# Finer-grained context and first-weight loads at the start, and the last output chunk split between the Vector and GpSimd engines at the end

A Trainium2 kernel in raw Bass, reviewed for correctness before it was run.

## The reference

~~~python
import numpy as np
import jax
import jax.numpy as jnp
def _softmax(x, axis=-1):
    return jax.nn.softmax(x, axis=axis)
def _gelu(x):
    return jax.nn.gelu(x, approximate=True)
def _silu(x):
    return jax.nn.silu(x)
def _sigmoid(x):
    return jax.nn.sigmoid(x)
def _layernorm(x, axis=-1, eps=1e-05):
    m = jnp.mean(x, axis=axis, keepdims=True)
    v = jnp.var(x, axis=axis, keepdims=True)
    return (x - m) / jnp.sqrt(v + eps)
def _scatter_add(tgt, idx, src, axis=0):
    return tgt.at[idx].add(src)
def _segment_sum(src, seg, n):
    return jax.ops.segment_sum(src, seg, n)
kernel_name = 'mk_flamingo_gated_d1_seqx_r4_ab7b42'
def setup_inputs(seed: int=0):
    np.random.seed(seed)
    _w = jnp.asarray
    def _rec_inputs():
        import jax
        import jax.numpy as jnp
        _rk = jax.random.key(seed)
        x = -0.0003929 + 0.9999 * jax.random.normal(jax.random.fold_in(_rk, 1), (4, 512, 1024), jnp.float32)
        _lenS = 512 - jax.random.randint(jax.random.fold_in(_rk, 7), (4,), 0, max(1, 512 // 4) + 1, jnp.int32)
        _lenS2 = 64 - jax.random.randint(jax.random.fold_in(_rk, 8), (4,), 0, max(1, 64 // 4) + 1, jnp.int32)
        _ctx_4096P = jax.random.normal(jax.random.fold_in(_rk, 11), (4, 16, 1024), jnp.float32)
        _ctx_4096c = jax.random.dirichlet(jax.random.fold_in(_rk, 511), 0.3 * jnp.ones((16,), jnp.float32), (4, 64))
        _ctx_4096t = jnp.einsum('bsk,bkd->bsd', _ctx_4096c, _ctx_4096P)
        _ctx_4096t = _ctx_4096t * jax.lax.rsqrt(jnp.mean(jnp.square(_ctx_4096t)) + 1e-12) * 0.953939
        ctx_4096 = 2.81802e-05 + 1.00001 * (_ctx_4096t + 0.3 * jax.random.normal(jax.random.fold_in(_rk, 611), (4, 64, 1024), jnp.float32))
        _validS = jnp.arange(512)[None, :] < _lenS[:, None]
        _validS2 = jnp.arange(64)[None, :] < _lenS2[:, None]
        _causal = jnp.tril(jnp.ones((512, 512), dtype=bool))
        mask_BxSxS2_ff0 = jnp.where(jnp.ones((4, 512, 64), dtype=bool), 0.0, -1000000000.0).astype(jnp.float32)
        _g = jax.random.normal(jax.random.fold_in(_rk, 9001), (2, 1), jnp.float32)
        _g = jnp.sign(_g) * jnp.maximum(jnp.abs(_g), 1.0) + (_g == 0) * 1.0
        g_xattn = _g[0]
        g_ffn = _g[1]
        return (x, ctx_4096, mask_BxSxS2_ff0, g_xattn, g_ffn)
    x, ctx_4096, mask_BxSxS2_ff0, g_xattn, g_ffn = _rec_inputs()
    def _L0_xattn_setup():
        import jax, jax.numpy as jnp
        import numpy as np
        B, S, D = (4, 256, 1024)
        HQ, HKV, DK, DV = (32, 8, 128, 128)
        def apply_rope(x, positions):
            d = x.shape[-1]
            inv_freq = 1.0 / 10000.0 ** (jnp.arange(0, d, 2, dtype=jnp.float32) / d)
            ang = positions.astype(jnp.float32)[:, None] * inv_freq[None, :]
            cos = jnp.cos(ang)[None, None]
            sin = jnp.sin(ang)[None, None]
            x1, x2 = (x[..., :d // 2], x[..., d // 2:])
            return jnp.concatenate([x1 * cos - x2 * sin, x2 * cos + x1 * sin], axis=-1)
        key = jax.random.key(seed)
        ks = jax.random.split(key, 8)
        return {'query': jax.random.normal(ks[0], (B, S, D), jnp.float32), 'key': jax.random.normal(ks[1], (B, S, D), jnp.float32), 'value': jax.random.normal(ks[2], (B, S, D), jnp.float32), 'mask': jnp.zeros((B, S, S), jnp.float32), 'wq': jax.random.normal(ks[3], (D, HQ * DK), jnp.float32) * 0.02, 'wk': jax.random.normal(ks[4], (D, HKV * DK), jnp.float32) * 0.02, 'wv': jax.random.normal(ks[5], (D, HKV * DV), jnp.float32) * 0.02, 'wo': jax.random.normal(ks[6], (HQ * DV, D), jnp.float32) * 0.02, 'curr_seq_pos': 0}
    _L0_xattn_all = _L0_xattn_setup()
    _L0_xattn_in = {k: v for k, v in _L0_xattn_all.items() if k in ('wq', 'wk', 'wv', 'wo')}
    del _L0_xattn_all
    def _L0_ffn_setup():
        import jax, jax.numpy as jnp
        import numpy as np
        @jax.custom_vjp
        def ste_sign(w):
            return jnp.sign(w)
        def _ste_fwd(w):
            return (jnp.sign(w), w)
        def _ste_bwd(w, g):
            mask = ((w > -1) & (w < 1)).astype(g.dtype)
            return (g * mask,)
        ste_sign.defvjp(_ste_fwd, _ste_bwd)
        key = jax.random.key(seed)
        k = jax.random.split(key, 6)
        B, S, H, O, E = (4, 512, 1024, 1024, 8)
        return {'x': jax.random.normal(k[0], (B, S, H), dtype=jnp.float32), 'weight': jax.random.normal(k[1], (O, H), dtype=jnp.float32) * 0.02, 'bias': jax.random.normal(k[2], (O,), dtype=jnp.float32) * 0.02, 'gate_w': jax.random.normal(k[3], (E, H), dtype=jnp.float32) * 0.02, 'in_channel_scale': jax.random.normal(k[4], (E, H), dtype=jnp.float32), 'out_channel_scale': jax.random.normal(k[5], (E, O), dtype=jnp.float32)}
    _L0_ffn_all = _L0_ffn_setup()
    _L0_ffn_in = {k: v for k, v in _L0_ffn_all.items() if k in ('weight', 'bias', 'gate_w', 'in_channel_scale', 'out_channel_scale')}
    del _L0_ffn_all
    return {'x': x, 'ctx_4096': ctx_4096, 'mask_BxSxS2_ff0': mask_BxSxS2_ff0, 'g_xattn': g_xattn, 'g_ffn': g_ffn, 'L0_xattn_wq': _L0_xattn_in['wq'], 'L0_xattn_wk': _L0_xattn_in['wk'], 'L0_xattn_wv': _L0_xattn_in['wv'], 'L0_xattn_wo': _L0_xattn_in['wo'], 'L0_ffn_weight': _L0_ffn_in['weight'], 'L0_ffn_bias': _L0_ffn_in['bias'], 'L0_ffn_gate_w': _L0_ffn_in['gate_w'], 'L0_ffn_in_channel_scale': _L0_ffn_in['in_channel_scale'], 'L0_ffn_out_channel_scale': _L0_ffn_in['out_channel_scale']}
def reference(x, ctx_4096, mask_BxSxS2_ff0, g_xattn, g_ffn, L0_xattn_wq, L0_xattn_wk, L0_xattn_wv, L0_xattn_wo, L0_ffn_weight, L0_ffn_bias, L0_ffn_gate_w, L0_ffn_in_channel_scale, L0_ffn_out_channel_scale):
    import jax
    import jax.numpy as jnp
    def _L0_xattn_ref(query, key, value, mask, wq, wk, wv, wo, curr_seq_pos):
        import jax, jax.numpy as jnp
        import numpy as np
        B, S, D = (4, 256, 1024)
        HQ, HKV, DK, DV = (32, 8, 128, 128)
        def apply_rope(x, positions):
            d = x.shape[-1]
            inv_freq = 1.0 / 10000.0 ** (jnp.arange(0, d, 2, dtype=jnp.float32) / d)
            ang = positions.astype(jnp.float32)[:, None] * inv_freq[None, :]
            cos = jnp.cos(ang)[None, None]
            sin = jnp.sin(ang)[None, None]
            x1, x2 = (x[..., :d // 2], x[..., d // 2:])
            return jnp.concatenate([x1 * cos - x2 * sin, x2 * cos + x1 * sin], axis=-1)
        bs, sq, _ = query.shape
        sk = key.shape[1]
        n_groups = HQ // HKV
        q = (query @ wq).reshape(bs, sq, HQ, DK).transpose(0, 2, 1, 3)
        k = (key @ wk).reshape(bs, sk, HKV, DK)
        v = (value @ wv).reshape(bs, sk, HKV, DV)
        k = jnp.repeat(k, n_groups, axis=2).transpose(0, 2, 1, 3)
        v = jnp.repeat(v, n_groups, axis=2).transpose(0, 2, 1, 3)
        scale = jnp.sqrt(jnp.float32(DK))
        pos = curr_seq_pos + jnp.arange(sq)
        q = apply_rope(q, pos)
        k = apply_rope(k, curr_seq_pos + jnp.arange(sk))
        scores = jnp.einsum('bhqd,bhkd->bhqk', q, k) / scale
        m = jax.lax.dynamic_slice(mask, (0, curr_seq_pos, 0), (bs, sq, sk))
        attn = jax.nn.softmax(scores + m[:, None, :, :], axis=-1)
        out = jnp.einsum('bhqk,bhkd->bhqd', attn, v)
        out = out.transpose(0, 2, 1, 3).reshape(bs, sq, HQ * DV)
        return out @ wo
    def _L0_ffn_ref(x, weight, bias, gate_w, in_channel_scale, out_channel_scale):
        import jax, jax.numpy as jnp
        import numpy as np
        @jax.custom_vjp
        def ste_sign(w):
            return jnp.sign(w)
        def _ste_fwd(w):
            return (jnp.sign(w), w)
        def _ste_bwd(w, g):
            mask = ((w > -1) & (w < 1)).astype(g.dtype)
            return (g * mask,)
        ste_sign.defvjp(_ste_fwd, _ste_bwd)
        B, S, H = x.shape
        xf = x.reshape(-1, H)
        router_logits = xf @ gate_w.T
        routing = jax.nn.softmax(router_logits.astype(jnp.float32), axis=1).astype(x.dtype)
        in_scale = routing @ in_channel_scale
        out_scale = routing @ out_channel_scale
        wb = ste_sign(weight)
        out = xf * in_scale @ wb.T * out_scale + bias
        return out.reshape(B, S, -1)
    x = x + jnp.tanh(g_xattn[0]) * _L0_xattn_ref(_layernorm(x, axis=-1), ctx_4096, ctx_4096, mask_BxSxS2_ff0, L0_xattn_wq, L0_xattn_wk, L0_xattn_wv, L0_xattn_wo, 0)
    x = x + jnp.tanh(g_ffn[0]) * _L0_ffn_ref(_layernorm(x, axis=-1), L0_ffn_weight, L0_ffn_bias, L0_ffn_gate_w, L0_ffn_in_channel_scale, L0_ffn_out_channel_scale)
    return x
_drawn_inputs = setup_inputs
def setup_inputs(seed=0):
    import zlib
    import numpy as np
    out = dict(_drawn_inputs(seed))
    spreads = {}
    factors = {'L0_ffn_bias': 8.0}
    for name, (base, spread) in spreads.items():
        noise = np.random.default_rng([zlib.crc32(name.encode()), seed]).standard_normal(out[name].shape)
        drawn = base * np.exp(spread * noise) if base else spread * noise
        out[name] = jnp.asarray(drawn.astype(out[name].dtype))
    for name, factor in factors.items():
        out[name] = (out[name] * factor).astype(out[name].dtype)
    return out
~~~

## The kernel before

This version passed the check below.

Parts that the change does not touch are left out, as marked.

~~~python
from contextlib import ExitStack
from dataclasses import dataclass
import concourse.bass as bass
import numpy as np
from concourse import mybir
ALU = mybir.AluOpType
ACT = mybir.ActivationFunctionType
AX = mybir.AxisListType
F32 = mybir.dt.float32
F32R = mybir.dt.float32r
P = 128
B, S, D = 4, 512, 1024
SK = 64
HQ, HKV, DK = 32, 8, 128
E = 8
EPS = 1e-5
T = B * S
KT = D // P
HP = HQ // 2
HALF = DK // 2
TT = S // P
CTX = B * SK
GP = HKV // 2
NLN = T // P
PB = 2
NH = 2
CW = D // NH
BT = 256
NB = T // BT
WO_BUFS = 2
EARLY_P = 10
BLK = 32
NBLK = S // BLK
SOFTMAX_STEPS = 7
R = 4 * E
STRIP = 32
STRIPS = P // STRIP
# ... lines 38 to 56 left out
def prepare(nc, block, sems, a, scratch, x_hi, x_lo, w_raw, w_hi, w_lo, ident):
    NU = 2 * HKV
    UNITS = NU + 2
    KH = KT // 2
    XB = 3
    KEYS_AT, VALUES_AT = 6, HKV + 6
    with ExitStack() as ctx:
        def sb(name, shape, dt=F32):
            return ctx.enter_context(nc.sbuf_tensor(name, shape, dt))
        def sem(name):
            return sems.enter_context(nc.semaphore(name))
# ... lines 68 to 81 left out
        rstd = sb("rstd", [P, 2])
        mean_rstd = sb("mean_rstd", [P, 2])
        shift = sb("shift", [P, 2])
        minus_half = sb("minus_half", [P, 1])
        minus_one = sb("minus_one", [P, 1])
        kv_ps = [ctx.enter_context(nc.psum_tensor(f"kv_ps{i}", [P, 512], F32)) for i in range(4)]
        xt_ps = [ctx.enter_context(nc.psum_tensor(f"xt_ps{i}", [P, 4, P], F32)) for i in range(4)]
        ident_in = sem("ident_in")
        tables_in = sem("tables_in")
        ctx_in = [sem(f"ctx_in{h}") for h in range(2)]
        ctx_hi_ready = sem("ctx_hi_ready")
        ctx_lo_ready = sem("ctx_lo_ready")
        w_in = [sem(f"kw_in{i}") for i in range(4)]
        w_hi_ready = sem("kw_hi_ready")
        w_lo_ready = sem("kw_lo_ready")
        kv_done = sem("kv_done")
        k_read = sem("k_read")
        k_roped = sem("k_roped")
        k_stored = sem("k_stored")
# ... lines 101 to 110 left out
        shift_ready = sem("shift_ready")
        xn_ready = sem("xn_ready")
        xt_ready = sem("xt_ready")
        x_hi_ready = sem("x_hi_ready")
        x_lo_ready = sem("x_lo_ready")
        def raw(n):
            return w_raw[:, n % 2] if n % 4 < 2 else spare_raw[:, n % 2]
        def half(h):
            return slice(h * KH, (h + 1) * KH)
        def turn_tile(pe, i):
            if i == 0:
                pe.wait_ge(ident_in, 16)
            pe.wait_ge(xn_ready, i + 1)
            wait(pe, x_lo_ready, i - 1)
            for k in range(KT):
                last = pe.transpose(xt_ps[2 * (i % 2) + k // 4][:, k % 4, :],
                                    xn[:, i % 2, k * P:(k + 1) * P], ident[:])
            last.then_inc(xt_ready, 1)
        @block.sync
        def _(sp):
            def load_unit(n):
                if n >= 4:
                    sp.wait_ge(w_lo_ready, 2 * (n - 3))
                elif n >= 2:
                    sp.wait_ge(ctx_lo_ready, 2)
                sp.dma_start(raw(n), a["wkv"][n] if n < NU else a["wq"][0, n - NU]).then_inc(w_in[n % 4], 16)
            def store_keys(gp):
                sp.wait_ge(k_roped, gp + 1)
                for c in range(2):
                    sp.dma_start(scratch["keys"][c, gp * P:(gp + 1) * P, :], k_rot[:, 2 * c, :]).then_inc(k_stored, 16)
            def store_values(g):
                sp.wait_ge(v_lo_ready, g + 1)
                for c, part in enumerate((v_hi, v_lo)):
                    sp.dma_start(scratch["values"][c, g], part[:, g % 2].bitcast(F32)).then_inc(v_stored[g % 2], 16)
            for h in range(2):
                src = a["ctx_t"].rearrange("(k p) t -> p k t", p=P)[:, half(h)]
                sp.dma_start(ctx_raw[:, half(h)], src).then_inc(ctx_in[h], 16)
                load_unit(h)
            for i in range(XB):
                sp.dma_start(x_in[:, i], a["x"][i * P:(i + 1) * P, :]).then_inc(x_in_sem[i], 16)
            for n in range(2, UNITS):
                load_unit(n)
                if n >= KEYS_AT and n % 2 == 0 and (n - KEYS_AT) // 2 < GP:
                    store_keys((n - KEYS_AT) // 2)
                if n >= VALUES_AT:
                    store_values(n - VALUES_AT)
            for g in range(UNITS - VALUES_AT, HKV):
                store_values(g)
        @block.tensor
        def _(pe):
            for n in range(NU):
                if n < NU:
                    if n >= 4 + HKV:
                        pe.wait_ge(v_lo_ready, n - 4 - HKV + 1)
                    elif n >= 4:
                        pe.wait_ge(k_read, (n - 4) // 2 + 1)
                    for h in range(2):
                        if n == 0:
                            pe.wait_ge(ctx_hi_ready, h + 1)
                            pe.wait_ge(ctx_lo_ready, h + 1)
                        pe.wait_ge(w_hi_ready, 2 * n + h + 1)
                        pe.wait_ge(w_lo_ready, 2 * n + h + 1)
                        for k in range(h * KH, (h + 1) * KH):
                            last = three(pe, kv_ps[n % 4][:, 0:CTX], w_hi[:, n % 2, k, :], w_lo[:, n % 2, k, :],
                                         ctx_hi[:, k, :], ctx_lo[:, k, :], k == 0, k == KT - 1)
                        last.then_inc(kv_done, 1)
                if 1 <= n < NU:
                    turn_tile(pe, n - 1)
        @block.scalar
        def _(act):
            def split_unit(n):
                act.wait_ge(w_in[n % 4], 16 * (n // 4 + 1))
                for h in range(2):
                    wait(act, kv_done, 2 * (n - 2) + h + 1)
                    nc.scalar.copy(w_hi[:, n % 2, half(h)], raw(n)[:, half(h)]).then_inc(w_hi_ready, 1)
            def load_x(i):
                act.wait_ge(xn_ready, i - XB + 1)
                act.dma_start(x_in[:, i % XB], a["x"][i * P:(i + 1) * P, :]).then_inc(x_in_sem[i % XB], 16)
            def normalise(i):
                act.wait_ge(shift_ready, i + 1)
                wait(act, xt_ready, i - 1)
                nc.scalar.activation(xn[:, i % 2], x_in[:, i % XB], ACT.Identity, bias=shift[:, i % 2:i % 2 + 1],
                                     scale=rstd[:, i % 2:i % 2 + 1]).then_inc(xn_ready, 1)
            def value_high(g):
                act.wait_ge(kv_done, 2 * (g + HKV) + 2)
                wait(act, v_stored[g % 2], 32 * (g // 2))
                nc.scalar.copy(v_hi[:, g % 2], kv_ps[g % 4][:, 0:CTX]).then_inc(v_hi_ready, 1)
            def turned(i):
                act.wait_ge(xt_ready, i + 1)
                for j in range(2):
                    last = nc.scalar.copy(x_hi[:, 4 * j:4 * j + 4, i * P:(i + 1) * P], xt_ps[2 * (i % 2) + j][:])
                last.then_inc(x_hi_ready, 1)
            act.dma_start(ident[:], a["ident"]).then_inc(ident_in, 16)
            act.dma_start(cos_k[:], a["cos_k"]).then_inc(tables_in, 16)
            act.dma_start(sin_k[:], a["sin_k"]).then_inc(tables_in, 16)
            for h in range(2):
                act.wait_ge(ctx_in[h], 16)
                nc.scalar.copy(ctx_hi[:, half(h)], ctx_raw[:, half(h)]).then_inc(ctx_hi_ready, 1)
                if h == 0:
                    split_unit(0)
            for n in range(NU + 2):
                if n + 1 < UNITS:
                    split_unit(n + 1)
                if n < NLN:
                    normalise(n)
                if n + XB < NLN:
                    load_x(n + XB)
                if HKV <= n - 1 < NU:
                    value_high(n - 1 - HKV)
# ... lines 220 to 222 left out
        def _(pool):
            def reciprocal_deviation(i):
                at = (slice(None), slice(i % 2, i % 2 + 1))
                pool.wait_ge(var_ready, i + 1)
                wait(pool, xn_ready, i - 1)
                nc.gpsimd.tensor_tensor(rstd[at], var_eps[at], minus_half[:], ALU.pow).then_inc(rstd_ready, 1)
                pool.wait_ge(rstd_ready, i + 1)
                nc.gpsimd.tensor_tensor(mean_rstd[at], mean_var[:, i % 2, 0:1], rstd[at], ALU.mult).then_inc(mean_rstd_ready, 1)
                pool.wait_ge(mean_rstd_ready, i + 1)
                nc.gpsimd.tensor_tensor(shift[at], mean_rstd[at], minus_one[:], ALU.mult).then_inc(shift_ready, 1)
            nc.gpsimd.memset(minus_half[:], -0.5)
            nc.gpsimd.memset(minus_one[:], -1.0).then_inc(constants_ready, 1)
            pool.wait_ge(constants_ready, 1)
            for n in range(UNITS):
                for h in range(2):
                    pool.wait_ge(w_hi_ready, 2 * n + h + 1)
                    nc.gpsimd.tensor_tensor(w_lo[:, n % 2, half(h)], raw(n)[:, half(h)], w_hi[:, n % 2, half(h)].bitcast(F32),
                                            ALU.subtract).then_inc(w_lo_ready, 1)
# ... lines 241 to 245 left out
        def _(dve):
            def statistics(i):
# ... lines 248 to 255 left out
                nc.vector.tensor_scalar(var_eps[:, i % 2:i % 2 + 1], mean_var[:, i % 2, 1:2], EPS, None,
                                        ALU.add).then_inc(var_ready, 1)
            def rotate(gp):
                k1, k2 = kv_ps[(2 * gp) % 4][:, 0:CTX], kv_ps[(2 * gp + 1) % 4][:, 0:CTX]
                dve.wait_ge(kv_done, 2 * (2 * gp + 2))
                wait(dve, k_stored, 32 * gp)
                nc.vector.tensor_tensor(k_rot[:, 0], k1, cos_k[:], ALU.mult)
                nc.vector.tensor_tensor(k_rot[:, 1], k2, sin_k[:], ALU.mult)
                nc.vector.tensor_tensor(k_rot[:, 2], k2, cos_k[:], ALU.mult)
                nc.vector.tensor_tensor(k_rot[:, 3], k1, sin_k[:], ALU.mult).then_inc(k_read, 1)
                dve.wait_ge(k_read, gp + 1)
                nc.vector.tensor_tensor(k_rot[:, 0], k_rot[:, 0], k_rot[:, 1], ALU.subtract)
                nc.vector.tensor_tensor(k_rot[:, 2], k_rot[:, 2], k_rot[:, 3], ALU.add).then_inc(k_roped, 1)
            def value_low(g):
                dve.wait_ge(v_hi_ready, g + 1)
                wait(dve, v_stored[g % 2], 32 * (g // 2))
                nc.vector.tensor_tensor(v_lo[:, g % 2], kv_ps[g % 4][:, 0:CTX], v_hi[:, g % 2].bitcast(F32),
                                        ALU.subtract).then_inc(v_lo_ready, 1)
            def turned_low(i):
                dve.wait_ge(x_hi_ready, i + 1)
                for j in range(2):
                    at = (slice(None), slice(4 * j, 4 * j + 4), slice(i * P, (i + 1) * P))
                    last = nc.vector.tensor_tensor(x_lo[at], xt_ps[2 * (i % 2) + j][:], x_hi[at].bitcast(F32), ALU.subtract)
                last.then_inc(x_lo_ready, 1)
            for h in range(2):
                dve.wait_ge(ctx_hi_ready, h + 1)
                nc.vector.tensor_tensor(ctx_lo[:, half(h)], ctx_raw[:, half(h)], ctx_hi[:, half(h)].bitcast(F32),
                                        ALU.subtract).then_inc(ctx_lo_ready, 1)
            statistics(0)
            dve.wait_ge(tables_in, 32)
            for n in range(NU + 2):
                if n + 1 < NLN:
                    statistics(n + 1)
                if 0 <= n - 1 < HKV and (n - 1) % 2 == 1:
                    rotate((n - 1) // 2)
                if HKV <= n - 1 < NU:
# ... lines 292 to 298 left out
def attend_and_finish(nc, block, prepared, a, scratch, until_heads, x_hi, x_lo, w_raw, w_hi, w_lo, ident, out):
    VW_BUFS = 4
    NACC = TT
    PAIRS = B // PB
    ROUNDS = PAIRS * NH
    PHASES = ROUNDS * PB
    LAST = PHASES - 1
    SHORT_VW = {4: 0, 8: 1, 12: 2}
    FIRST_WO = {5: 11, 6: 12, 7: 13, 8: 14, 9: 15, 11: 16, 12: 17, 14: 18, 15: 19}
    LONG_WO = {0: 8, 1: 9, 2: 10, 3: 11, 4: 12, 5: 13, 6: 14, 7: 15, 8: 16, 9: 17, 11: 18, 13: 19}
    SHORT_WO = {4: 20, 8: 21, 12: 22, 14: 23}
    THREE_PLACES = 22
    P_LAG = 4
    NT = BT // P
    NC = NT * 2
    HW = D // 2
    NW = 4
    STEPS = NC * KT
    STEPS_G = 2 * B
    HEAD_STEPS = HKV * STEPS_G
    LAST_G = HKV - 1
    with ExitStack() as ctx:
        def sem(name):
            return ctx.enter_context(nc.semaphore(name))
        with ExitStack() as heads:
            def sb(name, shape, dt=F32):
                return heads.enter_context(nc.sbuf_tensor(name, shape, dt))
# ... lines 326 to 346 left out
        def sb(name, shape, dt=F32):
            return ctx.enter_context(nc.sbuf_tensor(name, shape, dt))
        banks = [ctx.enter_context(nc.psum_tensor(f"bank{i}", [P, 512], F32)) for i in range(8)]
# ... lines 350 to 361 left out
        def pieces(stack, name, plain=()):
            found = [{}, {}]
            for part in range(2):
                for at in reversed(range(2 * KT)):
                    dtype = F32 if (at, part) in plain else F32R
                    found[part][at] = stack.enter_context(nc.sbuf_tensor(f"{name}_{part}_{at}", [P, PB * S], dtype, side="right"))
# ... lines 368 to 372 left out
        with ExitStack() as project:
            in_project = pieces(project, "project")
        def half_piece(at, part, half):
            return in_project[part][at][:, half * S:(half + 1) * S]
        p_hi, p_lo = ([half_piece(early(3 + n // 2), part, n % 2) if n < EARLY_P else p_left[:, n - EARLY_P, part] for n in range(HP)]
# ... lines 378 to 405 left out
        in_feed = pieces(ctx, "feed", plain)
        def piece(at, part):
            return in_feed[part][at][:]
        def by_channel(at):
            return [piece(at, part).rearrange("p (k t) -> p k t", t=BT) for part in range(2)]
        x1n = [piece(early(0), t) for t in range(NT)]
# ... lines 412 to 557 left out
                slot(2 * g + 1, 1)
            for i in range(NB - 2, NB + 1):
                slot(i, i % 2)
        def vw_bank(k, h):
            return vw_ps[k % 2 if k >= HP else 0][h]
        def wk(i, m):
            return (wk_first if isinstance(i, int) and i == 0 else wk_later)[m]
        def of_m(pieces, m):
            return pieces[m // 2][:, 2 * (m % 2):2 * (m % 2) + 2, :]
        def x1_loads(i):
            return 16 * (i // 2 + 1)
        @block.sync
        def _(sp):
            def load_w(hp, c):
                if isinstance(hp, int) and hp == 1:
                    sp.wait_ge(prepared.w_lo_ready, 2 * (2 * HKV + 1 + c))
                wait(sp, w_lo_ready, 2 * (hp - 2) + c + 1)
                sp.dma_start(w_raw[:, c], a["wq"][bass.ds(hp, 1), c].rearrange("o p k n -> p (o k) n")).then_inc(w_in[c], 16)
            def load_keys(g):
                wait(sp, key_lo_ready, 2 * g)
                for c in range(2):
                    for h in range(2):
                        src = scratch["keys"][c].rearrange("(g f) t -> g f t", f=HALF)[bass.ds(g, 1)]
                        sp.dma_start(key_raw[h * HALF:(h + 1) * HALF, c],
                                     src.rearrange("o f (b s) -> (o f) b s", b=B)).then_inc(key_in, 16)
            def store_probs(g, j):
                u, i = STEPS_G * g + j, j % 2
# ... lines 585 to 590 left out
            def load_values(pair):
                for i in range(2):
                    sp.wait_ge(prepared.v_stored[i], 32 * HKV // 2)
                for n, part in enumerate((vt_hi, vt_lo)):
                    src = scratch["values"][n].rearrange("g p t -> p g t")[:, :, pair * P:(pair + 1) * P]
                    sp.dma_start(part[pair].bitcast(F32), src).then_inc(vt_in[pair], 16)
            def load_probs(phase, hp):
                batch, _ = batch_and_half(phase)
# ... lines 599 to 644 left out
            def first_block(hp):
# ... lines 646 to 654 left out
                load_signs(hp)
            sp.wait_ge(prepared.kv_done, 2 * 2 * HKV)
            sp.dma_start(cos_q[:], a["cos_q"]).then_inc(consts_in, 16)
            sp.dma_start(sin_q[:], a["sin_q"]).then_inc(consts_in, 16)
# ... lines 659 to 715 left out
            def load(i, j):
                sp.wait_ge(x1n_ready, i - 1)
                sp.wait_ge(x1b_ready, i - 1)
                sp.dma_start(x1[j], rows_block(scratch["x1"], i)).then_inc(x1_in[j], 16)
            def slot(i, j):
                if has(i, -2):
                    load(i + 2, j)
                if has(i, 1):
                    for c in range(NC):
                        sp.wait_ge(y_ready, NC * (i - 1) + c + 1)
                        dst = out.rearrange("(i n p) (h w) -> i n h p w", p=P, n=NT, h=2)[bass.ds(i - 1, 1), c // 2, c % 2]
                        sp.dma_start(dst.rearrange("o p w -> (o p) w"), y[:, c]).then_inc(y_stored[c], 16)
            load(2, 0)
            sp.wait_ge(x1_stored, 16 * PHASES)
            over_blocks(sp, slot)
            for c in range(NC):
                sp.wait_ge(y_stored[c], 16 * NB)
        @block.tensor
        def _(pe):
            def queries(g, j, c, ks):
# ... lines 736 to 738 left out
                if isinstance(g, int) and g == 0 and ks[0] == 0 and j < B:
                    if j == 0:
                        pe.wait_ge(prepared.w_hi_ready, 2 * (2 * HKV + 1 + c))
                        pe.wait_ge(prepared.w_lo_ready, 2 * (2 * HKV + 1 + c))
                    pe.wait_ge(prepared.v_lo_ready, min(HKV, HKV - 3 + 2 * j + c))
                    pe.wait_ge(prepared.x_lo_ready, max(TT * (j + 1), NLN - 1 if j == 1 else 0))
                if b == 0 and ks[0] == 0:
                    wait(pe, w_hi_ready, 2 * (hp - 1) + c + 1)
                    wait(pe, w_lo_ready, 2 * (hp - 1) + c + 1)
                if c == 0 and ks[0] == 0:
# ... lines 749 to 818 left out
            def products(i, j, steps):
                for step in steps:
                    c, k = step // KT, step % KT
                    t, h = c // 2, c % 2
                    if k == 0:
                        wait(pe, os_copied, NC * i + c)
                        pe.matmul(o_ps[:], r_stack_t[:, j, t * P:(t + 1) * P], scale_stack[1][:, h * HW:(h + 1) * HW],
                                  start=True, stop=True).then_inc(os_done, 1)
                        wait(pe, y_part_ready, NC * i + c - 1)
                    if c == 0 and k % 2 == 0:
                        pe.wait_ge(xs_lo_ready, NW * i + k // 2 + 1)
# ... lines 830 to 944 left out
        def _(act):
# ... lines 946 to 993 left out
            def split_wo(k, h):
# ... lines 995 to 998 left out
                wait(act, vw_done, u - 2 * WO_BUFS + 1)
                nc.scalar.copy(wo_hi[:, k % WO_BUFS, h], wo_raw_half(k, h)).then_inc(wo_hi_ready, 1)
            def split_vw(k, h):
                rnd, hp = k // HP, k % HP
                rows_of = slice(h * SK, (h + 1) * SK)
                act.wait_ge(vw_done, 2 * k + h + 1)
                if k >= VW_BUFS:
                    act.wait_ge(av_done, place((k - VW_BUFS) // HP * PB, (k - VW_BUFS) % HP) + 1)
                nc.scalar.copy(vw_first_hi[k % VW_BUFS][rows_of], vw_bank(k, h)[0:SK, :]).then_inc(vw_hi_ready, 1)
                if rnd >= 1:
                    act.wait_ge(av_done, place((rnd - 1) * PB + 1, hp) + 1)
                nc.scalar.copy(vw_kept_hi[hp][rows_of], vw_bank(k, h)[SK:P, :]).then_inc(vw_hi_ready, 1)
            def sign(k):
                act.wait_ge(sign_raw_in[k % 2], 16 * (k // 2 + 1))
# ... lines 1013 to 1016 left out
            def store_sign(k):
                act.wait_ge(sign_ready, k + 1)
                act.dma_start(scratch["signs"][k], rows[:, k % 2]).then_inc(sign_stored[k % 2], 16)
            def signs(at):
                if at == 0:
                    all_stored(act)
# ... lines 1023 to 1030 left out
            def copy_out_scales(i, c):
                act.wait_ge(os_done, NC * i + c + 1)
                wait(act, y_part_ready, NC * i + c - 1)
                nc.scalar.copy(out_scale[:, c % 2], o_ps[:]).then_inc(os_copied, 1)
            def normalise(i, j, t):
                if t == 0:
# ... lines 1037 to 1041 left out
            def turned(i, m):
                act.wait_ge(tb_done, NW * i + m + 1)
                nc.scalar.copy(of_m(x1n_t, m), wk(i, m)[:].rearrange("p (k t) -> p k t", k=2)).then_inc(x1n_t_ready, 1)
            def copy_logits(i):
                act.wait_ge(logits_done, i + 1)
                wait(act, lt_done, i)
                if isinstance(i, int) and i == 0:
                    act.wait_ge(wo_lo_ready, 2 * ROUNDS * HP)
                nc.scalar.copy(logits_t, r_ps[:, 0:BT]).then_inc(logits_copied, 1)
            def routing_exp(i):
                act.wait_ge(r_shift_ready, i + 1)
                nc.scalar.activation(r_exp, routing[:], ACT.Exp).then_inc(r_exp_ready, 1)
            def copy_routing(i, j):
                act.wait_ge(rt_done, i + 1)
                wait(act, os_done, NC * (i - 1))
                nc.scalar.copy(r_stack_t[:, j, :], r_ps[:, 0:BT]).then_inc(r_stack_t_ready, 1)
            def high(i, j, m):
                act.wait_ge(xs_ready, NW * i + m + 1)
                nc.scalar.copy(of_m(xs_hi[j], m), of_m(xs, m)).then_inc(xs_hi_ready, 1)
            def first_block(hp):
                if hp == 0:
# ... lines 1063 to 1125 left out
            def slot(i, j):
# ... lines 1127 to 1142 left out
                if has(i, 0):
                    wait(act, f_done, NC * (i - 1))
                    high(i, j, 0)
                    high(i, j, 1)
# ... lines 1147 to 1153 left out
        def _(pool):
            def split_w(hp, c):
                pool.wait_ge(w_hi_ready, 2 * (hp - 1) + c + 1)
                nc.gpsimd.tensor_tensor(w_lo[:, c], w_raw[:, c], w_hi[:, c].bitcast(F32), ALU.subtract).then_inc(w_lo_ready, 1)
            def query_low(g, j):
                u = STEPS_G * g + j
# ... lines 1160 to 1163 left out
            def turned_low(g, j):
                u, i = STEPS_G * g + j, j % 2
                pool.wait_ge(pt_hi_ready, u + 1)
                wait(pool, pt_stored[i], 32 * (4 * g + j // 2))
                nc.gpsimd.tensor_tensor(pt_lo[:, i], pt[:], pt_hi[:, i].bitcast(F32), ALU.subtract).then_inc(pt_lo_ready, 1)
            def over_sums(g, j):
                u = STEPS_G * g + j
                pool.wait_ge(inv_ready, u + 1)
                wait(pool, pt_ready, u)
                nc.gpsimd.tensor_tensor(probs[:], shifted[:], row_inv[:].unsqueeze(2).to_broadcast([P, NBLK, BLK]),
                                        ALU.mult).then_inc(probs_ready, 1)
            def step(g, j):
                hp = 2 * g + j // B
# ... lines 1177 to 1196 left out
            def deviation(i):
                pool.wait_ge(var_ready, i + 1)
                wait(pool, x1n_ready, i)
                nc.gpsimd.tensor_tensor(rstd[:], var_eps[:], minus_half[:], ALU.pow).then_inc(rstd_ready, 1)
                pool.wait_ge(rstd_ready, i + 1)
                nc.gpsimd.tensor_tensor(shift[:], mean_var[:, :, 0], rstd[:], ALU.mult).then_inc(mean_scaled, 1)
                pool.wait_ge(mean_scaled, i + 1)
                nc.gpsimd.tensor_tensor(shift[:], shift[:], minus_one[:], ALU.mult).then_inc(shift_ready, 1)
            def with_bias(i, j):
                wait(pool, y_ready, NC * (i - 1))
                pool.wait_ge(x1_in[j], x1_loads(i))
                for t in range(NT):
                    done = nc.gpsimd.tensor_tensor(x1b[j][t], x1[j][:, t], bias, ALU.add)
                done.then_inc(x1b_ready, 1)
            def add(i, j, c):
                t, h = c // 2, c % 2
                pool.wait_ge(y_part_ready, NC * i + c + 1)
                pool.wait_ge(x1b_ready, i + 1)
                wait(pool, y_stored[c], 16 * i)
                nc.gpsimd.tensor_tensor(y[:, c], y_part[:, c % 2], x1b[j][t][:, h * HW:(h + 1) * HW], ALU.add).then_inc(y_ready, 1)
            def split_low(k, h):
                i = k % WO_BUFS
                pool.wait_ge(wo_hi_ready, 2 * k + h + 1)
                nc.gpsimd.tensor_tensor(wo_lo[:, i, h], wo_raw_half(k, h), wo_hi[:, i, h].bitcast(F32), ALU.subtract).then_inc(wo_lo_ready, 1)
            over_key_heads(pool, step)
            split_low(1, 0)
            query_low(LAST_G, STEPS_G - 1)
            split_low(1, 1)
            for k in range(2, ROUNDS * HP):
# ... lines 1226 to 1233 left out
                elif k == 2 * HP:
                    all_stored(pool)
                    nc.gpsimd.memset(minus_one[:], -1.0)
                    nc.gpsimd.memset(minus_half[:], -0.5).then_inc(half_ready, 1)
            pool.wait_ge(half_ready, 1)
            deviation(0)
# ... lines 1240 to 1257 left out
        def _(dve):
# ... lines 1259 to 1263 left out
            def rotate(g, j):
# ... lines 1265 to 1267 left out
                nc.vector.tensor_tensor(rope_ps[:], q1, cos_q[:], ALU.mult)
                nc.vector.tensor_tensor(prod[:], q2, sin_q[:], ALU.mult).then_inc(prod_ready, 1)
                dve.wait_ge(prod_ready, 2 * u + 1)
                wait(dve, q_lo_ready, 2 * u - 1)
                nc.vector.tensor_tensor(rot[:, 0], rope_ps[:], prod[:], ALU.subtract).then_inc(rot_ready, 1)
                dve.wait_ge(rot_ready, 2 * u + 1)
                nc.vector.tensor_tensor(prod[:], q1, sin_q[:], ALU.mult)
                nc.vector.tensor_tensor(rope_ps[:], q2, cos_q[:], ALU.mult).then_inc(prod_ready, 1)
                dve.wait_ge(prod_ready, 2 * u + 2)
                wait(dve, q_lo_ready, 2 * u)
                nc.vector.tensor_tensor(rot[:, 1], rope_ps[:], prod[:], ALU.add).then_inc(rot_ready, 1)
            def add_mask(g, j):
                if isinstance(g, int) and g == 0 and j == 0:
                    dve.wait_ge(mask_in, 16)
                dve.wait_ge(st_done, STEPS_G * g + j + 1)
                nc.vector.tensor_tensor(masked[:, j % 2], st_ps[:], mask[:, j % B], ALU.add).then_inc(masked_ready, 1)
            def turn_scores(g, j):
                u = STEPS_G * g + j
# ... lines 1286 to 1305 left out
            def sums(g, j):
                u = STEPS_G * g + j
                dve.wait_ge(exps_ready, u + 1)
                nc.vector.tensor_reduce(part_sum[:], shifted[:], AX.X, ALU.add).then_inc(softmax_step, 1)
                dve.wait_ge(softmax_step, SOFTMAX_STEPS * u + 5)
                nc.vector.tensor_copy(part_ps[:, 1], part_sum[:]).then_inc(softmax_step, 1)
                dve.wait_ge(softmax_step, SOFTMAX_STEPS * u + 6)
                both_halves(row_sum, part_sum, part_ps[:, 1], ALU.add).then_inc(softmax_step, 1)
                dve.wait_ge(softmax_step, SOFTMAX_STEPS * u + 7)
                wait(dve, probs_ready, u)
# ... lines 1316 to 1339 left out
            def rows_done(phase, t):
# ... lines 1341 to 1344 left out
                nc.vector.scalar_tensor_tensor(out=x_q[:, t], in0=acc_ps[t][:], scalar=tanh_x[:, 0:1], in1=x_q[:, t],
                                               op0=ALU.mult, op1=ALU.add).then_inc(x1_ready, 1)
            def statistics(i, j):
                dve.wait_ge(x1_in[j], x1_loads(i))
# ... lines 1349 to 1356 left out
            def mean_variance(i):
# ... lines 1358 to 1360 left out
                dve.wait_ge(mean_ready, i + 1)
                nc.vector.tensor_scalar(var_eps[:], mean_var[:, :, 1], EPS, None, ALU.add).then_inc(var_ready, 1)
            def shifted_logits(i):
                dve.wait_ge(lt_done, i + 1)
# ... lines 1365 to 1368 left out
            def stacked_routing(i):
                dve.wait_ge(r_exp_ready, i + 1)
                nc.vector.tensor_reduce(r_sum[:], r_exp, AX.X, ALU.add).then_inc(r_sum_ready, 1)
                dve.wait_ge(r_sum_ready, i + 1)
                nc.vector.reciprocal(r_inv[:], r_sum[:]).then_inc(r_inv_ready, 1)
                dve.wait_ge(r_inv_ready, i + 1)
                nc.vector.tensor_tensor(r_probs, r_exp, r_inv[:].unsqueeze(2).to_broadcast([P, NT, E]),
                                        ALU.mult).then_inc(routing_ready, 1)
                dve.wait_ge(routing_ready, i + 1)
                wait(dve, rt_done, i)
# ... lines 1379 to 1388 left out
            def scaled_input(i, m):
                dve.wait_ge(is_done, NW * i + m + 1)
                wait(dve, xs_lo_ready, NW * (i - 1) + m + 1)
                nc.vector.tensor_tensor(of_m(xs, m), wk(i, m)[:].rearrange("p (k t) -> p k t", k=2), of_m(x1n_t, m), ALU.mult).then_inc(xs_ready, 1)
            def low(i, j, m):
                dve.wait_ge(xs_hi_ready, NW * i + m + 1)
                nc.vector.tensor_tensor(of_m(xs_lo[j], m), of_m(xs, m), of_m(xs_hi[j], m).bitcast(F32), ALU.subtract).then_inc(xs_lo_ready, 1)
            def scaled(i, c):
                dve.wait_ge(f_done, NC * i + c + 1)
                dve.wait_ge(os_copied, NC * i + c + 1)
                wait(dve, y_ready, NC * i + c - 1)
                nc.vector.tensor_tensor(y_part[:, c % 2], f_ps[c % 2][:], out_scale[:, c % 2], ALU.mult).then_inc(y_part_ready, 1)
            def first_block(hp):
                if hp == 0:
                    slot_free(dve, -1)
                    for n in range(2):
                        done = nc.vector.memset(scale_stack[n].bitcast(F32), 0.0)
                    done.then_inc(zeroed, 1)
                elif hp == 2:
                    slot_free(dve, 1)
                    nc.vector.memset(r_stack_t.bitcast(F32), 0.0).then_inc(zeroed, 1)
                elif hp == 3:
                    dve.wait_ge(scales_in, 16 * (STRIPS + 1))
                    dve.wait_ge(small_in, 48)
                    nc.vector.tensor_scalar(scale_raw[1][0:R], scale_raw[1][0:R], tanh_f[0:R, 0:1], None, ALU.mult).then_inc(scales_step, 1)
                    dve.wait_ge(scales_step, 1)
                    dve.wait_ge(zeroed, 1)
# ... lines 1416 to 1429 left out
                elif hp == 7:
                    dve.wait_ge(bias_in, 16)
                    nc.vector.tensor_scalar(bias, bias, tanh_f[:, 0:1], None, ALU.mult).then_inc(bias_ready, 1)
                    statistics(1, 1)
                elif hp == 8:
# ... lines 1435 to 1448 left out
            def rows_of_phase(phase):
# ... lines 1450 to 1452 left out
                for t in range(NACC):
                    rows_done(phase, t)
            dve.wait_ge(prepared.kv_done, 2 * 2 * HKV)
            for part in (key_hi, key_lo):
                done = nc.vector.memset(part[:].bitcast(F32), 0.0)
# ... lines 1458 to 1520 left out
                        if m >= 1:
                            low(i, j, m - 1)
                if has(i, 1):
                    scaled(i - 1, 2)
                if has(i, 0):
                    low(i, j, NW - 1)
                if has(i, 1):
                    scaled(i - 1, 3)
            over_blocks(dve, slot)
_OUT = ((B, S, D), "float32")
def build(nc, a, out):
    scratch = {
        "keys": nc.dram_tensor("keys_scratch", (2, HKV * HALF, CTX), F32, kind="Internal").ap(),
        "values": nc.dram_tensor("values_scratch", (2, HKV, P, CTX), F32, kind="Internal").ap(),
        "probs": nc.dram_tensor("probs_scratch", (2, HP, P, T), F32, kind="Internal").ap(),
        "signs": nc.dram_tensor("signs_scratch", (KT, P, D), F32, kind="Internal").ap(),
        "x1": nc.dram_tensor("x1_scratch", (T, D), F32, kind="Internal").ap(),
    }
    with ExitStack() as kept:
        ident = kept.enter_context(nc.sbuf_tensor("ident", [P, P], F32))
        w_raw = kept.enter_context(nc.sbuf_tensor("w_raw", [P, 2, KT, P], F32))
        kept.enter_context(nc.sbuf_tensor("edge", [P, 24], F32, side="right"))
        w_hi, w_lo = (kept.enter_context(nc.sbuf_tensor(name, [P, 2, KT, P], F32R, side="right")) for name in ("w_hi", "w_lo"))
        with ExitStack() as until_heads:
            x_hi, x_lo = (until_heads.enter_context(nc.sbuf_tensor(name, [P, KT, T], F32R, side="right")) for name in ("x_hi", "x_lo"))
# ... lines 1546 to 1548 left out
def constants():
# ... lines 1550 to 1555 left out
    return {
        "minus_if_lo": np.tile(-(row // E % 2 == 1).astype(np.float32)[:, None], (STRIPS, 1)), "strip_sum": np.tile(np.eye(STRIP, E, dtype=np.float32), (STRIPS, 1)),
        "ident": np.eye(P, dtype=np.float32), "cos_q": cos, "sin_q": sin,
        "cos_k": np.tile(cos[:, :SK] * scale, (1, B)), "sin_k": np.tile(sin[:, :SK] * scale, (1, B)),
    }
def laid_out(x, ctx_4096, mask_BxSxS2_ff0, g_xattn, g_ffn, L0_xattn_wq, L0_xattn_wk, L0_xattn_wv, L0_xattn_wo,
# ... lines 1562 to 1565 left out
    return {
        "x": n(x).reshape(T, D),
        "ctx_t": n(ctx_4096).reshape(CTX, D).T,
        "mask": np.tile(n(mask_BxSxS2_ff0).transpose(2, 0, 1), (2, 1, 1)),
# ... lines 1570 to 1576 left out
        "scales": np.stack([np.tile(n(s), (4, 1)) for s in (L0_ffn_in_channel_scale, L0_ffn_out_channel_scale)], 1),
    }
def kernel(**inputs):
# ... lines 1580 to 1583 left out
    for name, value in (laid_out(**inputs) | constants()).items():
        value = np.ascontiguousarray(value)
        arrays[f"in_{name}"] = value
        aps[name] = nc.dram_tensor(f"in_{name}", value.shape, mybir.dt.from_np(value.dtype), kind="ExternalInput").ap()
    out = nc.dram_tensor("out_y", (T, D), F32, kind="ExternalOutput").ap()
# ... lines 1589 to 1592 left out
~~~

## The change

The change shortens both ends of the kernel. At the start, the context load is cut into three pieces and the first key/value weight unit into two, interleaved on the SP queue so that splitting and the first matmuls can begin sooner; the existing `w_in[2]` and `w_in[3]` semaphores signal two of the extra pieces, and `arrivals(n)` accounts for them. At the end, the last 512-column output chunk is halved: GpSimd adds the first half while the Vector engine scales and adds the second half itself in `last_half`. The final store waits for one more `y_ready` increment.

~~~diff
--- before.py
+++ after.py
@@ -87,9 +87,9 @@
         kv_ps = [ctx.enter_context(nc.psum_tensor(f"kv_ps{i}", [P, 512], F32)) for i in range(4)]
         xt_ps = [ctx.enter_context(nc.psum_tensor(f"xt_ps{i}", [P, 4, P], F32)) for i in range(4)]
         ident_in = sem("ident_in")
         tables_in = sem("tables_in")
-        ctx_in = [sem(f"ctx_in{h}") for h in range(2)]
+        ctx_in = [sem(f"ctx_in{q}") for q in range(2)]
         ctx_hi_ready = sem("ctx_hi_ready")
         ctx_lo_ready = sem("ctx_lo_ready")
         w_in = [sem(f"kw_in{i}") for i in range(4)]
         w_hi_ready = sem("kw_hi_ready")
@@ -116,8 +116,12 @@
         def raw(n):
             return w_raw[:, n % 2] if n % 4 < 2 else spare_raw[:, n % 2]
         def half(h):
             return slice(h * KH, (h + 1) * KH)
+        def third(q):
+            return slice(2 * q, 2 * q + 2) if q < 2 else half(1)
+        def arrivals(n):
+            return 16 * (n // 4 + 1 + (n % 4 >= 2))
         def turn_tile(pe, i):
             if i == 0:
                 pe.wait_ge(ident_in, 16)
             pe.wait_ge(xn_ready, i + 1)
@@ -131,9 +135,9 @@
             def load_unit(n):
                 if n >= 4:
                     sp.wait_ge(w_lo_ready, 2 * (n - 3))
                 elif n >= 2:
-                    sp.wait_ge(ctx_lo_ready, 2)
+                    sp.wait_ge(ctx_lo_ready, 3)
                 sp.dma_start(raw(n), a["wkv"][n] if n < NU else a["wq"][0, n - NU]).then_inc(w_in[n % 4], 16)
             def store_keys(gp):
                 sp.wait_ge(k_roped, gp + 1)
                 for c in range(2):
@@ -141,12 +145,15 @@
             def store_values(g):
                 sp.wait_ge(v_lo_ready, g + 1)
                 for c, part in enumerate((v_hi, v_lo)):
                     sp.dma_start(scratch["values"][c, g], part[:, g % 2].bitcast(F32)).then_inc(v_stored[g % 2], 16)
-            for h in range(2):
-                src = a["ctx_t"].rearrange("(k p) t -> p k t", p=P)[:, half(h)]
-                sp.dma_start(ctx_raw[:, half(h)], src).then_inc(ctx_in[h], 16)
-                load_unit(h)
+            ctx_src = a["ctx_t"].rearrange("(k p) t -> p k t", p=P)
+            sp.dma_start(ctx_raw[:, third(0)], ctx_src[:, third(0)]).then_inc(ctx_in[0], 16)
+            sp.dma_start(raw(0)[:, half(0)], a["wkv"][0][:, half(0)]).then_inc(w_in[2], 16)
+            sp.dma_start(ctx_raw[:, third(1)], ctx_src[:, third(1)]).then_inc(ctx_in[1], 16)
+            sp.dma_start(raw(0)[:, half(1)], a["wkv"][0][:, half(1)]).then_inc(w_in[0], 16)
+            sp.dma_start(ctx_raw[:, third(2)], ctx_src[:, third(2)]).then_inc(w_in[3], 16)
+            load_unit(1)
             for i in range(XB):
                 sp.dma_start(x_in[:, i], a["x"][i * P:(i + 1) * P, :]).then_inc(x_in_sem[i], 16)
             for n in range(2, UNITS):
                 load_unit(n)
@@ -164,26 +171,30 @@
                         pe.wait_ge(v_lo_ready, n - 4 - HKV + 1)
                     elif n >= 4:
                         pe.wait_ge(k_read, (n - 4) // 2 + 1)
                     for h in range(2):
-                        if n == 0:
-                            pe.wait_ge(ctx_hi_ready, h + 1)
-                            pe.wait_ge(ctx_lo_ready, h + 1)
                         pe.wait_ge(w_hi_ready, 2 * n + h + 1)
                         pe.wait_ge(w_lo_ready, 2 * n + h + 1)
                         for k in range(h * KH, (h + 1) * KH):
+                            if n == 0 and k in (0, 2, 4):
+                                pe.wait_ge(ctx_hi_ready, k // 2 + 1)
+                                pe.wait_ge(ctx_lo_ready, k // 2 + 1)
                             last = three(pe, kv_ps[n % 4][:, 0:CTX], w_hi[:, n % 2, k, :], w_lo[:, n % 2, k, :],
                                          ctx_hi[:, k, :], ctx_lo[:, k, :], k == 0, k == KT - 1)
                         last.then_inc(kv_done, 1)
                 if 1 <= n < NU:
                     turn_tile(pe, n - 1)
         @block.scalar
         def _(act):
             def split_unit(n):
-                act.wait_ge(w_in[n % 4], 16 * (n // 4 + 1))
+                act.wait_ge(w_in[n % 4], arrivals(n))
                 for h in range(2):
-                    wait(act, kv_done, 2 * (n - 2) + h + 1)
-                    nc.scalar.copy(w_hi[:, n % 2, half(h)], raw(n)[:, half(h)]).then_inc(w_hi_ready, 1)
+                    split_half(n, h)
+            def split_half(n, h):
+                wait(act, kv_done, 2 * (n - 2) + h + 1)
+                nc.scalar.copy(w_hi[:, n % 2, half(h)], raw(n)[:, half(h)]).then_inc(w_hi_ready, 1)
+            def context_high(q):
+                nc.scalar.copy(ctx_hi[:, third(q)], ctx_raw[:, third(q)]).then_inc(ctx_hi_ready, 1)
             def load_x(i):
                 act.wait_ge(xn_ready, i - XB + 1)
                 act.dma_start(x_in[:, i % XB], a["x"][i * P:(i + 1) * P, :]).then_inc(x_in_sem[i % XB], 16)
             def normalise(i):
@@ -202,13 +213,18 @@
                 last.then_inc(x_hi_ready, 1)
             act.dma_start(ident[:], a["ident"]).then_inc(ident_in, 16)
             act.dma_start(cos_k[:], a["cos_k"]).then_inc(tables_in, 16)
             act.dma_start(sin_k[:], a["sin_k"]).then_inc(tables_in, 16)
-            for h in range(2):
-                act.wait_ge(ctx_in[h], 16)
-                nc.scalar.copy(ctx_hi[:, half(h)], ctx_raw[:, half(h)]).then_inc(ctx_hi_ready, 1)
-                if h == 0:
-                    split_unit(0)
+            act.wait_ge(ctx_in[0], 16)
+            context_high(0)
+            act.wait_ge(w_in[2], 16)
+            split_half(0, 0)
+            act.wait_ge(ctx_in[1], 16)
+            context_high(1)
+            act.wait_ge(w_in[0], 16)
+            split_half(0, 1)
+            act.wait_ge(w_in[3], 16)
+            context_high(2)
             for n in range(NU + 2):
                 if n + 1 < UNITS:
                     split_unit(n + 1)
                 if n < NLN:
@@ -276,11 +292,11 @@
                 for j in range(2):
                     at = (slice(None), slice(4 * j, 4 * j + 4), slice(i * P, (i + 1) * P))
                     last = nc.vector.tensor_tensor(x_lo[at], xt_ps[2 * (i % 2) + j][:], x_hi[at].bitcast(F32), ALU.subtract)
                 last.then_inc(x_lo_ready, 1)
-            for h in range(2):
-                dve.wait_ge(ctx_hi_ready, h + 1)
-                nc.vector.tensor_tensor(ctx_lo[:, half(h)], ctx_raw[:, half(h)], ctx_hi[:, half(h)].bitcast(F32),
+            for q in range(3):
+                dve.wait_ge(ctx_hi_ready, q + 1)
+                nc.vector.tensor_tensor(ctx_lo[:, third(q)], ctx_raw[:, third(q)], ctx_hi[:, third(q)].bitcast(F32),
                                         ALU.subtract).then_inc(ctx_lo_ready, 1)
             statistics(0)
             dve.wait_ge(tables_in, 32)
             for n in range(NU + 2):
@@ -563,8 +579,10 @@
         def wk(i, m):
             return (wk_first if isinstance(i, int) and i == 0 else wk_later)[m]
         def of_m(pieces, m):
             return pieces[m // 2][:, 2 * (m % 2):2 * (m % 2) + 2, :]
+        def ended(i, c):
+            return isinstance(i, int) and i == NB - 1 and c == NC - 1
         def x1_loads(i):
             return 16 * (i // 2 + 1)
         @block.sync
         def _(sp):
@@ -721,9 +739,9 @@
                 if has(i, -2):
                     load(i + 2, j)
                 if has(i, 1):
                     for c in range(NC):
-                        sp.wait_ge(y_ready, NC * (i - 1) + c + 1)
+                        sp.wait_ge(y_ready, NC * (i - 1) + c + 1 + ended(i - 1, c))
                         dst = out.rearrange("(i n p) (h w) -> i n h p w", p=P, n=NT, h=2)[bass.ds(i - 1, 1), c // 2, c % 2]
                         sp.dma_start(dst.rearrange("o p w -> (o p) w"), y[:, c]).then_inc(y_stored[c], 16)
             load(2, 0)
             sp.wait_ge(x1_stored, 16 * PHASES)
@@ -1212,9 +1230,10 @@
                 t, h = c // 2, c % 2
                 pool.wait_ge(y_part_ready, NC * i + c + 1)
                 pool.wait_ge(x1b_ready, i + 1)
                 wait(pool, y_stored[c], 16 * i)
-                nc.gpsimd.tensor_tensor(y[:, c], y_part[:, c % 2], x1b[j][t][:, h * HW:(h + 1) * HW], ALU.add).then_inc(y_ready, 1)
+                w = HW // 2 if ended(i, c) else HW
+                nc.gpsimd.tensor_tensor(y[:, c, 0:w], y_part[:, c % 2, 0:w], x1b[j][t][:, h * HW:h * HW + w], ALU.add).then_inc(y_ready, 1)
             def split_low(k, h):
                 i = k % WO_BUFS
                 pool.wait_ge(wo_hi_ready, 2 * k + h + 1)
                 nc.gpsimd.tensor_tensor(wo_lo[:, i, h], wo_raw_half(k, h), wo_hi[:, i, h].bitcast(F32), ALU.subtract).then_inc(wo_lo_ready, 1)
@@ -1396,9 +1415,17 @@
             def scaled(i, c):
                 dve.wait_ge(f_done, NC * i + c + 1)
                 dve.wait_ge(os_copied, NC * i + c + 1)
                 wait(dve, y_ready, NC * i + c - 1)
-                nc.vector.tensor_tensor(y_part[:, c % 2], f_ps[c % 2][:], out_scale[:, c % 2], ALU.mult).then_inc(y_part_ready, 1)
+                w = HW // 2 if ended(i, c) else HW
+                nc.vector.tensor_tensor(y_part[:, c % 2, 0:w], f_ps[c % 2][:, 0:w], out_scale[:, c % 2, 0:w], ALU.mult).then_inc(y_part_ready, 1)
+            def last_half(j):
+                i, c, at = NB - 1, NC - 1, slice(HW // 2, HW)
+                nc.vector.tensor_tensor(y_part[:, c % 2, at], f_ps[c % 2][:, at], out_scale[:, c % 2, at], ALU.mult).then_inc(y_part_ready, 1)
+                dve.wait_ge(y_part_ready, NC * NB + 1)
+                dve.wait_ge(x1b_ready, NB)
+                dve.wait_ge(y_stored[c], 16 * i)
+                nc.vector.tensor_tensor(y[:, c, at], y_part[:, c % 2, at], x1b[j][NT - 1][:, HW + HW // 2:], ALU.add).then_inc(y_ready, 1)
             def first_block(hp):
                 if hp == 0:
                     slot_free(dve, -1)
                     for n in range(2):
@@ -1526,8 +1553,9 @@
                     low(i, j, NW - 1)
                 if has(i, 1):
                     scaled(i - 1, 3)
             over_blocks(dve, slot)
+            last_half((NB - 1) % 2)
 _OUT = ((B, S, D), "float32")
 def build(nc, a, out):
     scratch = {
         "keys": nc.dram_tensor("keys_scratch", (2, HKV * HALF, CTX), F32, kind="Internal").ap(),
~~~

## The check

The check is the build for the chip, then a run in the instruction-level simulator with its race detector on. The run must end, and the outputs must be finite and agree with the reference within bounds. The ways it can end:

A. it passes
B. a data race: two accesses to the same memory (SBUF, PSUM or DRAM) that nothing orders, a PSUM bank conflict among them
C. a semaphore race: a wait that different increments can meet, or an increment or clear that is not ordered with a wait and can change what the wait sees
D. deadlock or hang: instructions wait on each other for ever, whether the build finds the cycle, the simulator stops, or the run times out
E. NaN or inf turns up in an output or on the way
F. wrong values: finite, but they differ from the reference by more than the check allows
G. a read of memory that was never written or still holds another tile's data, or an access out of bounds
H. the build refuses the kernel: no space, an operand or instruction that the hardware rules do not allow, or a check of the builder such as low-precision accumulation
I. the chip stops the program with an error

## The review, before the run

**Start: reused semaphores.**
- `w_in[2]` takes 16 from the first half of unit 0, then 16 from each of units 2, 6, 10 and 14. `arrivals` gives 32, 48, 64, 80, which matches.
- `w_in[3]` takes 16 from `third(2)` of the context, then units 3, 7, 11 and 15, with the same numbers. `w_in[0]` and `w_in[1]` keep their old counts.
- `load_unit(2)` and `load_unit(3)` sit behind `sp.wait_ge(ctx_lo_ready, 3)`. That needs `context_high(2)`, which ACT issues after its waits for 16 on `w_in[2]` and `w_in[3]`. The second increment therefore cannot meet the first wait.
- Later loads wait on `w_lo_ready, 2 * (n - 3)`, which follows the earlier ACT wait on the same semaphore.

**Start: data.**
- The thirds are k 0:2, 2:4 and 4:8. PE waits at k = 0, 2, 4 for counts 1, 2, 3 of `ctx_hi_ready` and `ctx_lo_ready`. All eight slices are covered.
- GpSimd reads each half of `raw(0)` after `w_hi_ready`, which follows the matching DMA wait.
- If `spare_raw` shares memory with `ctx_raw`, count 3 covers every read of the context.
- No cycle: SP issues both halves, all three thirds and unit 1 before its first wait.

**End: buffers.** NB = 8, NC = 4, HW = 512. Slots 6, 7 and 8 have Python integers, so `ended(7, 3)` is true in SP, GpSimd and DVE alike.
- `y_part[:, 1]`: GpSimd's read in `add(7, 1)` is ordered by DVE's `y_ready` wait for 30. The two halves are disjoint afterwards.
- `last_half` waits for `y_part_ready` 33 before reading its own product.
- `x1b[1][1]` is ready at `x1b_ready` 8. Columns 768: are 256 wide, matching `y[:, 3, 256:512]`.
- `y[:, 3]` is free after `y_stored[3]` reaches 112, the store of block 6.
- `f_ps[1]` and `out_scale[:, 1]` are not written again after block 7. GpSimd touches no PSUM.
- Shapes, fp32 dtypes and arithmetic are unchanged by the halving.

**End: `y_ready`, the place that deserves the least trust.** This semaphore had one incrementing engine, GpSimd, so a count named a particular add. `last_half` adds a second source with `.then_inc(y_ready, 1)`. The total is 33, and the last store correctly waits for 28 + 3 + 1 + 1 = 33. The intermediate waits must also be checked.

SP waits for 29, 30 and 31 before storing chunks 0, 1 and 2 of block 7. Before `last_half`, DVE's latest view of GpSimd is `wait(dve, y_ready, NC * i + c - 1)` in `scaled(7, 3)`: 28 + 3 - 1 = 30. That proves `add(7, 0)` and `add(7, 1)` finished, so waits 29 and 30 are safe. It says nothing about `add(7, 2)`, which normally makes 31.

The other waits do not close the gap:
- `y_part_ready` 33 is DVE's own count.
- `x1b_ready` 8 concerns `with_bias`.
- `y_stored[3]` 112 concerns block 6.
- `f_done` 32 and `os_copied` 32 trace back to `y_part_ready`, not to GpSimd's `add(7, 2)`.

So `last_half` and `add(7, 2)` are unordered. With 30 on the semaphore, DVE's increment can make it 31. SP's `sp.wait_ge(y_ready, 31)` then passes, and the DMA reads `y[:, 2]` while GpSimd may still be writing it.

In likely timing the add wins: products for chunk 3 take 8 k-steps, several microseconds, against roughly one microsecond for the GpSimd add. Values would probably come out right. A detector that checks which increments can meet a wait does not accept timing. A separate semaphore for the DVE half, or a DVE wait for `y_ready` 32 before its add, would order it.

**Remaining doubt.** A detector that trusts only the order observed in the run would let this through. One that drops the ambiguous edge could report the read of `y[:, 2]` as a data race instead.

Chances: A 24%, B 7%, C 63%, D 1%, E 0.5%, F 1.5%, G 1%, H 1.5%, I 0.5%.
Forecast: C.

## The result

The version failed with a semaphore race.

~~~text
SemaphoreRace: DVE (I-12638) increments semaphore 251:y_ready from 32 to 33 and is not ordered after SP (I-2539)'s wait for it >= 31, which can be met by Pool (I-10290) (incremented it to 31) and also by this update: on hardware the wait may pass after either.
~~~

## The repair

A later version passed the same check. Against the failing version:

~~~diff
--- before.py
+++ after.py
@@ -734,19 +734,21 @@
             def load(i, j):
                 sp.wait_ge(x1n_ready, i - 1)
                 sp.wait_ge(x1b_ready, i - 1)
                 sp.dma_start(x1[j], rows_block(scratch["x1"], i)).then_inc(x1_in[j], 16)
             def slot(i, j):
                 if has(i, -2):
                     load(i + 2, j)
                 if has(i, 1):
                     for c in range(NC):
-                        sp.wait_ge(y_ready, NC * (i - 1) + c + 1 + ended(i - 1, c))
+                        sp.wait_ge(y_ready, NC * (i - 1) + c + 1)
+                        if ended(i - 1, c):
+                            sp.wait_ge(y_part_ready, NC * NB + 2)
                         dst = out.rearrange("(i n p) (h w) -> i n h p w", p=P, n=NT, h=2)[bass.ds(i - 1, 1), c // 2, c % 2]
                         sp.dma_start(dst.rearrange("o p w -> (o p) w"), y[:, c]).then_inc(y_stored[c], 16)
             load(2, 0)
             sp.wait_ge(x1_stored, 16 * PHASES)
             over_blocks(sp, slot)
             for c in range(NC):
                 sp.wait_ge(y_stored[c], 16 * NB)
         @block.tensor
         def _(pe):
@@ -1418,19 +1420,19 @@
                 wait(dve, y_ready, NC * i + c - 1)
                 w = HW // 2 if ended(i, c) else HW
                 nc.vector.tensor_tensor(y_part[:, c % 2, 0:w], f_ps[c % 2][:, 0:w], out_scale[:, c % 2, 0:w], ALU.mult).then_inc(y_part_ready, 1)
             def last_half(j):
                 i, c, at = NB - 1, NC - 1, slice(HW // 2, HW)
                 nc.vector.tensor_tensor(y_part[:, c % 2, at], f_ps[c % 2][:, at], out_scale[:, c % 2, at], ALU.mult).then_inc(y_part_ready, 1)
                 dve.wait_ge(y_part_ready, NC * NB + 1)
                 dve.wait_ge(x1b_ready, NB)
                 dve.wait_ge(y_stored[c], 16 * i)
-                nc.vector.tensor_tensor(y[:, c, at], y_part[:, c % 2, at], x1b[j][NT - 1][:, HW + HW // 2:], ALU.add).then_inc(y_ready, 1)
+                nc.vector.tensor_tensor(y[:, c, at], y_part[:, c % 2, at], x1b[j][NT - 1][:, HW + HW // 2:], ALU.add).then_inc(y_part_ready, 1)
             def first_block(hp):
                 if hp == 0:
                     slot_free(dve, -1)
                     for n in range(2):
                         done = nc.vector.memset(scale_stack[n].bitcast(F32), 0.0)
                     done.then_inc(zeroed, 1)
                 elif hp == 2:
                     slot_free(dve, 1)
                     nc.vector.memset(r_stack_t.bitcast(F32), 0.0).then_inc(zeroed, 1)
~~~

## Which parts matter

Each of these was run through the same check:

- only the part of the repair at lines 743 to 743 (from `sp.wait_ge(y_ready, NC * (i - 1) + c + 1 + ended(i - 1, c))`) of the failing version: failed with a semaphore race, as before
- only the part of the repair at lines 1427 to 1427 (from `nc.vector.tensor_tensor(y[:, c, at], y_part[:, c % 2, at], x1b[j][NT -`) of the failing version: deadlocked ("DeadlockException: Deadlock detected! / simulate(): machine quiescent with 5 timeline(s) still parked — deadlock: /   core 0 I-12645: parked on SemWait { wait: SyncWait { sync_type: semaphore, id: 97, ant_name: Some("barrier_Pool_Activation_PE_DVE_SP_release"), wait_mode: sem_ge_imm, wait_value: Some(1), wait_reg: None }, receive_overhead_ns: 4 }")

## Why

**The counts.** `NC` is 4 and `NB` is 8. GpSimd's `add(i, c)` raises `y_ready` once per chunk, so `add(7, 2)` is increment 4 * 7 + 2 + 1 = 31 and `add(7, 3)` is 32. The change adds a second source in `last_half`, whose final Vector instruction also ends in `.then_inc(y_ready, 1)`. The total becomes 33.

SP stores the chunks of block 7 behind `sp.wait_ge(y_ready, NC * (i - 1) + c + 1 + ended(i - 1, c))`, which gives waits of 29, 30, 31 and 33. The last one is safe, because 33 needs every increment. The wait for 31 is meant to say that `add(7, 2)` has filled `y[:, 2]`.

**What Vector knows.** Its last look at `y_ready` is in `scaled(7, 3)`: `wait(dve, y_ready, NC * i + c - 1)`, which is 30. So its increment cannot meet the waits for 29 or 30. After that, `last_half` waits on three other counts:
- `y_part_ready` 33, which Vector raises itself;
- `x1b_ready` 8, which belongs to `with_bias`;
- `y_stored[3]` 112, which belongs to block 6.

None of these follows from `add(7, 2)` or from SP's wait. With 30 on the semaphore, either GpSimd's or Vector's increment can make it 31.

**The message.** It names these parties: SP's wait for `>= 31`, Pool's increment to 31, and the Vector update "from 32 to 33". In the simulated run Vector came last. The checker objects to an order that is permitted, not to one that occurred.

**The repair.** It moves Vector's last increment to `y_part_ready`, taking that to 32 + 2 = 34. SP's last store then waits for `y_ready` 32 and for `y_part_ready` `NC * NB + 2`. `y_ready` again has GpSimd as its only source, and in the printed code `y_part_ready` is raised only by Vector. Each count names one instruction again, and the last store is held for both halves of `y[:, 3]`. This cures the fault; it does not merely quiet the check.

Both parts are needed:
- With only line 743 changed, Vector still raises `y_ready`, and the run failed with the race as before. `y_part_ready` would end at 33 against a wait for 34, but that run reported the race.
- With only line 1427 changed, `y_ready` ends at 32 while SP's last store still waits for 33. In code order, GpSimd's last increment is `add(7, 3)`, and no increment follows it, so the wait starves; there is no cycle. The run deadlocked. The one parked line printed is a wait for the release of a barrier of all five engines. That SP is the starved engine is inferred from the counts.

The finer loads at the start, `arrivals`, and the reuse of `w_in[2]` and `w_in[3]` stayed in the passing version and have nothing to do with the fault. Neither do the half widths in `add` and `scaled`.

**Not settled.** A Vector wait for `y_ready` 31 or more before its increment should also stop that increment from meeting SP's wait. Whether the checker accepts it is not run.

## On a chip

It could do harm: if GpSimd's `add(7, 2)` finished only after Vector's increment, SP could store `y[:, 2]` while it still held some of block 6's values, and one chunk of the output would then be wrong with no error. This rests on the code and on the tool's words "on hardware the wait may pass after either"; the Trainium skill's "Trainium Architecture — The Big Picture" says that engines run in parallel and are ordered only by semaphores. In the simulated run the adds came first, so the bad order is allowed but was not observed.

## The review in hindsight

The review was right, and named the same semaphore, the same wait and the same pair of increments as the tool. The deciding step was to ask what Vector had last observed: "28 + 3 - 1 = 30. That proves `add(7, 0)` and `add(7, 1)` finished, so waits 29 and 30 are safe. It says nothing about `add(7, 2)`, which normally makes 31." It then went through the other waits in `last_half` one by one and found none that reached GpSimd's add.

It checked the total of 33 against the last wait and did not stop there; that total is correct and hides the fault. Its view that the add usually wins agrees with the message, where Vector's update took the count from 32 to 33. Its clearance of the reused `w_in` semaphores is borne out by the passing version, which keeps them. Of its two proposed fixes, moving the Vector half to another semaphore is in substance what the repair did, with the existing `y_part_ready`; the extra Vector wait is not run.

## What to carry to other kernels

When a second engine begins to increment a semaphore that one engine used to raise alone, a correct final total is not enough. Check every smaller wait on it that is not meant to count the new increment: where that wait could also be met by the new increment in place of a counted one, as here, the new increment must come after something that proves the count already reached that wait. Giving the new source a semaphore that only its own engine's compute instructions raise, as here, keeps each count tied to one instruction; the waits on that semaphore have to be checked too. Move the increment and the wait together, since here each half of the repair alone failed, one with the race and one with a deadlock.
